# A change to a kernel

A Trainium2 kernel in raw Bass. Each change is traced through the code before it is run; then its result is given, and at the end why.

## The inputs

The reference program's inputs, by name, type and shape:

~~~text
x: float32 [8, 256, 256]
ctx_1024: float32 [8, 77, 256]
L0_attn_mem: float32 [64, 256]
L0_attn_wq: float32 [256, 256]
L0_attn_wk: float32 [256, 256]
L0_attn_wv: float32 [256, 256]
L0_attn_wo: float32 [256, 256]
L0_attn_w1: float32 [1024, 256]
L0_attn_b1: float32 [1024]
L0_attn_w2: float32 [256, 1024]
L0_attn_b2: float32 [256]
L0_attn_lin1: float32 [256, 256]
L0_attn_lin2: float32 [256, 256]
L0_attn_alpha: float32 []
L0_attn_theta: float32 []
L0_xattn_Wq: float32 [256, 256]
L0_xattn_bq: float32 [256]
L0_xattn_Wk: float32 [256, 256]
L0_xattn_bk: float32 [256]
L0_xattn_Wv: float32 [256, 256]
L0_xattn_bv: float32 [256]
L0_xattn_Wo: float32 [256, 256]
L0_xattn_bo: float32 [256]
L0_ffn_router_w: float32 [256, 8]
L0_ffn_router_b: float32 [8]
L0_ffn_routed_w1: float32 [8, 256, 128]
L0_ffn_routed_w3: float32 [8, 256, 128]
L0_ffn_routed_w2: float32 [8, 128, 256]
L0_ffn_shared_w1: float32 [2, 256, 128]
L0_ffn_shared_w3: float32 [2, 256, 128]
L0_ffn_shared_w2: float32 [2, 128, 256]
L1_attn_q_proj: float32 [16, 256, 16]
L1_attn_k_proj: float32 [16, 256, 16]
L1_attn_v_proj: float32 [16, 256, 16]
L1_attn_q_bias: float32 [16, 1, 16]
L1_attn_k_bias: float32 [16, 1, 16]
L1_attn_v_bias: float32 [16, 1, 16]
L1_attn_ln1_g: float32 [256]
L1_attn_ln1_b: float32 [256]
L1_attn_ln2_g: float32 [256]
L1_attn_ln2_b: float32 [256]
L1_attn_ff1_w: float32 [256, 512]
L1_attn_ff1_b: float32 [512]
L1_attn_ff2_w: float32 [512, 256]
L1_attn_ff2_b: float32 [256]
L1_xattn_Wq1: float32 [16, 256, 16]
L1_xattn_bq1: float32 [16, 16]
L1_xattn_Wk1: float32 [16, 256, 16]
L1_xattn_bk1: float32 [16, 16]
L1_xattn_Wv1: float32 [16, 256, 16]
L1_xattn_bv1: float32 [16, 16]
L1_xattn_Wo1: float32 [256, 256]
L1_xattn_bo1: float32 [256]
L1_xattn_Wq2: float32 [16, 256, 16]
L1_xattn_bq2: float32 [16, 16]
L1_xattn_Wk2: float32 [16, 256, 16]
L1_xattn_bk2: float32 [16, 16]
L1_xattn_Wv2: float32 [16, 256, 16]
L1_xattn_bv2: float32 [16, 16]
L1_xattn_Wo2: float32 [256, 256]
L1_xattn_bo2: float32 [256]
L1_ffn_kernel: bfloat16 [256, 256]
L1_ffn_input_scale: float32 [1]
L1_ffn_kernel_scale: float32 [1]
L1_ffn_bias: bfloat16 [256]
L2_attn_w_qkv: float32 [192, 256]
L2_attn_w_out: float32 [256, 64]
L2_xattn_Wq: float32 [256, 256]
L2_xattn_bq: float32 [256]
L2_xattn_Wk: float32 [256, 256]
L2_xattn_bk: float32 [256]
L2_xattn_Wv: float32 [256, 256]
L2_xattn_bv: float32 [256]
L2_xattn_Wo: float32 [256, 256]
L2_xattn_bo: float32 [256]
L2_ffn_gamma_x: float32 [256]
L2_ffn_gamma_slot: float32 [256]
L2_ffn_slot_embeds: float32 [8, 128, 256]
L2_ffn_w1: float32 [256, 1024]
L2_ffn_w2: float32 [1024, 256]
L3_attn_Wa: float32 [256, 256]
L3_attn_ba: float32 [256]
L3_attn_Wb: float32 [256, 256]
L3_attn_bb: float32 [256]
L3_attn_Wc: float32 [256, 256]
L3_attn_bc: float32 [256]
L3_attn_gamma: float32 [256]
L3_attn_beta: float32 [256]
L3_attn_h0: float32 [1, 256]
L3_xattn_fm_w: float32 [16, 16]
L3_xattn_fm_b: float32 [16]
L3_xattn_fc_w: float32 [256, 512]
L3_xattn_fc_b: float32 [256]
L3_ffn_cn_w1: float32 [256, 256]
L3_ffn_cn_b1: float32 [256]
L3_ffn_cn_w2: float32 [256, 128]
L3_ffn_cn_b2: float32 [128]
L3_ffn_cn_w3: float32 [128, 64]
L3_ffn_cn_b3: float32 [64]
L3_ffn_cn_w4: float32 [64, 1]
L3_ffn_cn_b4: float32 [1]
L3_ffn_gc_w1: float32 [256, 128]
L3_ffn_gc_b1: float32 [128]
L3_ffn_gc_w2: float32 [128, 64]
L3_ffn_gc_b2: float32 [64]
L3_ffn_gc_w3: float32 [64, 1]
L3_ffn_gc_b3: float32 [1]
L3_ffn_adaptive_range: float32 [1]
~~~

## The kernel

This version passes the check below. Parts that the changes do not touch are left out, as marked.

~~~python
from contextlib import ExitStack
import concourse.bass as bass
from concourse import mybir
F32 = mybir.dt.float32
BF16 = mybir.dt.bfloat16
U32 = mybir.dt.uint32
I32 = mybir.dt.int32
ALU = mybir.AluOpType
ACT = mybir.ActivationFunctionType
AX = mybir.AxisListType.X
P = 128
B, SEQ, D = 8, 256, 256
# ... lines 13 to 59 left out
COLS = [("L0_attn_b1", 8), ("L0_xattn_bq", KC), ("L0_xattn_bk", KC), ("L1_attn_bq", KC), ("L1_attn_bk", KC),
# ... lines 61 to 64 left out
        ("L3_ffn_cb3", 1), ("L3_ffn_gb1", 1), ("L3_ffn_gb2", 1), ("sign", 1), ("mean", 1), ("one", 1), ("halves", 2),
# ... lines 66 to 72 left out
    at, out = 0, {}
# ... lines 74 to 95 left out
class Signals:
    def __init__(self, pool, stage, trips, lanes, ahead=(), **per):
        self.stage, self.trips, self.lanes, self.per = stage, trips, lanes, per
        at = {n: pool.called(stage, n) for n in per}
        self.sems = {n: pool.lanes(at[n], lanes) for n in per}
        self.before = [(sem, value) for n in ("done", "zT") if n in pool.sems
                       for sem, value in zip(pool.sems[n], pool.raised[n]) if value]
        self.base = {n: list(pool.raised[at[n]]) for n in per}
# ... lines 104 to 109 left out
    def at(self, name, lane, trip, n):
        k = self.per[name]
        assert n <= k, (self.stage, name, n, k)
        return self.sems[name][lane], trip * k + (self.base[name][lane] + n)
# ... lines 114 to 126 left out
    def __init__(self, tensor, size, at=0):
        self.tensor, self.size, self.at = tensor, size, at
# ... lines 129 to 158 left out
    at, n = k.pack[stage][name]
# ... lines 160 to 162 left out
    at, n = k.rows[stage][name]
    return k.rowslot[stage][0:1, at:at + n]
def spread_of(k, stage, name):
    at, n = k.spread[stage][name]
    return k.slot[stage][:, at:at + n]
def col_of(k, name, c=0, parts=P):
    at, _ = k.colpos[name]
# ... lines 170 to 173 left out
def mask_of(k, name):
    at, n = k.maskpos[name]
    return k.masks[:, at:at + n]
# ... lines 177 to 181 left out
    for _ in range(3):
# ... lines 183 to 216 left out
    of = lambda t: k.stats[:, 6 * (SPARE + t):6 * (SPARE + t + 1)]
# ... lines 218 to 261 left out
def products(k, out, pairs, row=None, start=True):
# ... lines 263 to 265 left out
    if row is not None:
        ins = k.nc.tensor.matmul(out, k.ones[0:1, 0:out.shape[0]], row, start=False, stop=True)
# ... lines 268 to 272 left out
def zT_tensor(k, pe, sig, trip, bufs, at=1):
# ... lines 274 to 276 left out
def zT_scalar(k, act, sig, trip, bufs, at=1):
# ... lines 278 to 284 left out
    for _ in range(lanes):
# ... lines 286 to 299 left out
        per.update(z=1, zT_ps=1, zT=1, k_ps=1, k=1)
# ... lines 301 to 310 left out
def after(eng, s, u, name, i=1):
# ... lines 312 to 317 left out
def hide_later(k, out, mask):
    k.nc.tensor.matmul(out, k.identb[:, :], mask, start=True, stop=False, skip_group_check=True)
def pair_scores_tensor(k, pe, s, u, before, r):
# ... lines 321 to 328 left out
    if u.a.wide:
        for j in range(4):
            for i in range(4):
                ins = k.nc.tensor.matmul(k.ps[:, HI + i, j * CTX:(j + 1) * CTX],
                                         s.qT[u.at][group(i), j, r * P:(r + 1) * P], s.kT[u.at][group(i), j, :],
                                         start=True, stop=True, skip_group_check=True)
    elif not u.a.causal:
        for c in range(KC):
            for i in range(4):
                ins = k.nc.tensor.matmul(k.ps[:, HI + i, c * 2 * CTX:(c + 1) * 2 * CTX],
                                         qT[group(i), c, r * P:(r + 1) * P], kT[group(i), c, :], start=True,
                                         stop=True, skip_group_check=True)
    elif r == 0:
        for i in range(4):
            hide_later(k, k.ps[:, HI + i, :], mask_of(k, "self"))
        for c in range(KC):
            for i in range(4):
                ins = k.nc.tensor.matmul(k.ps[:, HI + i, c * SEQ:(c + 1) * SEQ], qT[group(i), c, 0:P],
                                         cut(kT[group(i), c, :], half=2)[:, :, 0:P], start=False, stop=True,
                                         skip_group_check=True)
    else:
        for i in range(4):
            hide_later(k, cut(k.ps[:, HI + i, :], slot=4)[:, 1::2, :], mask_of(k, "self")[:, 0:2 * P])
        for i in range(4):
            ins = k.nc.tensor.matmul(k.ps[:, HI + i, :], qT[group(i), r - 1, P:2 * P], kT[group(i), r - 1, :],
                                     start=False, stop=True, skip_group_check=True)
# ... lines 355 to 377 left out
def turn_tops_tensor(k, pe, s, u, b, at=0):
    after(pe, s, u, "part", 4)
    out = k.ps[:, b, at:at + P].bitcast(BF16)
    for t in (0, 1):
        ins = k.nc.tensor.transpose(out[:, t * P:(t + 1) * P], s.parts[:, t].rearrange("p i r -> p (i r)"),
                                    k.identb[:, :])
    ins.then_inc(*s.sig.up(u.a.p + "mT_ps"))
def turn_tops_scalar(k, act, s, u, b, at=0):
    after(act, s, u, "mT_ps")
    k.nc.scalar.activation(s.mT, k.ps[:, b, at:at + P].bitcast(BF16), ACT.Copy).then_inc(*s.sig.up(u.a.p + "mT"))
def turned_pair(k, s, u, c, q, keys, at, fresh):
    n = q.stop - q.start
    for ab in (0, 1):
        j, out = 2 * c + ab, slice(at + ab * n, at + (ab + 1) * n)
        for i in range(4):
            k.nc.tensor.matmul(k.ps[0:u.a.nk, HI + i, out], k.pick[group(i), j * P:j * P + u.a.nk], s.mT[group(i), q],
                               start=fresh, stop=False, skip_group_check=True)
# ... lines 395 to 398 left out
        for i in range(4):
            ins = k.nc.tensor.matmul(k.ps[0:u.a.nk, HI + i, out], kT[group(i)], qT[group(i)], start=False, stop=True,
                                     skip_group_check=True)
# ... lines 402 to 430 left out
def pair_outputs_tensor(k, pe, s, u, before, c):
# ... lines 432 to 434 left out
    for j in (2 * c, 2 * c + 1):
        at = j % 2 * SEQ
        for i in range(4):
            ins = k.nc.tensor.matmul(k.ps[PAD * i:PAD * i + u.a.vw, LO + c, at:at + SEQ], v[0:nk, 0, 4 * j + i, :],
                                     s.prob[0:nk, i, j * SEQ:(j + 1) * SEQ], start=True, stop=not u.a.causal,
                                     skip_group_check=True)
        if u.a.causal:
            for i in range(4):
                ins = k.nc.tensor.matmul(k.ps[PAD * i:PAD * i + VW, LO + c, at + P:at + SEQ], v[:, 1, 4 * j + i, :],
                                         s.prob1[:, i, j * P:(j + 1) * P], start=False, stop=True,
                                         skip_group_check=True)
# ... lines 446 to 564 left out
    at = lambda i: steps[i] if 0 <= i < len(steps) else None
# ... lines 566 to 578 left out
        now, last, older, soon, _ = neighbours(s.steps, p)
# ... lines 580 to 624 left out
        now, last, _, soon, _ = neighbours(s.steps, p)
# ... lines 626 to 647 left out
        now, last, _, soon, later = neighbours(s.steps, p)
# ... lines 649 to 739 left out
def fp8_products_tensor(k, pe, s, u, before, b=2):
# ... lines 741 to 790 left out
    s.ready = Signals(k.signals, st, 1, 1, f_prep=27, f_kernel=1)
    k.stats_ready["L1_ffn"] = s.sig.at("stats", 0, B - 1, 1)
    return s
def L1_xattn_tensor(k, pe, s):
    enter(k, pe, s.sig)
    first = s.steps[0]
    quant, _, _ = fp8_times(s)
# ... lines 798 to 801 left out
    ends, one = len(s.steps) - 1, s.ahead
    for p in range(ends + 1):
        now, last, older, soon, _ = neighbours(s.steps, p)
# ... lines 805 to 808 left out
        if p == ends:
            pe.wait_ge(*one.sig.at("qk", 0, 0, 1))
# ... lines 811 to 830 left out
        if now:
            if soon and soon.a.causal:
                after(pe, s, soon, "zT")
            if p in quant:
                experts(pe, s, quant[p], "zT")
            turn_tops_tensor(k, pe, s, now, 3)
            turned_scores_tensor(k, pe, s, now, 0)
        if p == ends:
            step_z_tensor(k, pe, one, 1, 3)
        if soon and soon.a.causal:
            own_v_tensor(k, pe, s, soon, 2)
            query_tensor(k, s, soon, s.zT, 3)
        elif soon:
            if last:
                after(pe, s, last, "o")
                after(pe, s, soon, "kv")
                turn_tensor(k, s.o, k.ps[:, 2, :]).then_inc(*s.sig.up(last.a.p + "oT_ps"))
            pe.wait_ge(*s.sig.at("hT", 0, soon.n, 1))
            query_tensor(k, s, soon, s.hT[soon.n % 2], 3)
        if now:
            turned_scores_tensor(k, pe, s, now, 1)
        if p == ends:
            step_qk_tensor(k, pe, one, 1, 3)
            experts(pe, s, quant[p - 1], "scaled")
        if last and (soon is None or soon.a.causal):
            after(pe, s, last, "o")
            after(pe, s, soon, "kv")
            turn_tensor(k, s.o, k.ps[:, 2, :]).then_inc(*s.sig.up(last.a.p + "oT_ps"))
        if now and not now.a.causal:
            pair_outputs_tensor(k, pe, s, now, last, 0)
        if p == ends - 1:
            after(pe, s, soon, "q")
            step_z_tensor(k, pe, one, 0, 3)
        if last:
            after(pe, s, last, "oT")
        if last and last.a.causal:
            for c in range(KC):
                ins = proj_feature(k, k.ps[:, 2, c * SEQ:(c + 1) * SEQ], w_of(k, s.stage, "wo1", KC), s.oT, c * P, P)
            ins.then_inc(*s.sig.up("hT_ps"))
        elif last:
            token_out_tensor(k, s, s.oT, w_of(k, s.stage, "wo2", KC), 2).then_inc(*s.sig.up("out_ps"))
        if now and now.a.causal:
            turned_scores_tensor(k, pe, s, now, 2)
        if p == ends - 1:
            pe.wait_ge(*k.loaded["L2_attn"])
            step_qk_tensor(k, pe, one, 0, 3)
        if p == ends:
            pe.wait_ge(*one.sig.at("qk", 0, 1, 1))
            step_v_tensor(k, pe, one, 0, 3)
            pair_outputs_tensor(k, pe, s, now, last, 1)
        if p in quant:
            fp8_products_tensor(k, pe, s, quant[p], last)
        if now and now.a.causal:
            pair_outputs_tensor(k, pe, s, now, last, 0)
def turned_mean_scalar(k, act, s, u, b):
    after(act, s, u, "oT_ps")
    k.nc.scalar.activation(flat(s.oT), k.ps[:, b, :], ACT.Copy).then_inc(*s.sig.up(u.a.p + "oT"))
def L1_xattn_scalar(k, act, s):
    enter(k, act, s.sig)
    turned_z_scalar(k, act, s, s.steps[0], 3)
    query_scalar(k, act, s, s.steps[0], 3)
    quant, _, _ = fp8_times(s)
    ends, one = len(s.steps) - 1, s.ahead
    for p in range(ends + 1):
        now, last, _, soon, _ = neighbours(s.steps, p)
        if last:
            pair_raw_scalar(k, act, s, last, 1)
        if p == ends:
            fp8_scaled_scalar(k, act, s, quant[p - 1])
        if p in quant:
            fp8_turn_scalar(k, act, s, quant[p])
        if soon and soon.a.causal:
            turned_z_scalar(k, act, s, soon, 3)
        if now:
            turn_tops_scalar(k, act, s, now, 3)
            turned_probs_scalar(k, act, s, now, 0)
        if p == ends:
            step_z_scalar(k, act, one, 1, 3)
        if soon:
            query_scalar(k, act, s, soon, 3)
# ... lines 911 to 921 stand in the diff
            pair_raw_scalar(k, act, s, now, 0)
        if p == ends - 1:
            step_z_scalar(k, act, one, 0, 3)
            step_qk_scalar(k, act, one, 0, 3)
        if p == ends:
            step_v_scalar(k, act, one, 0, 3)
            pair_raw_scalar(k, act, s, now, 1)
            fp8_scaled_scalar(k, act, s, quant[p])
        if last and last.a.causal:
            act.wait_ge(*s.sig.at("hT_ps", 0, last.n, 1))
            for c in range(KC):
                ins = k.nc.scalar.activation(s.hT[last.n % 2][:, c, :], k.ps[:, 2, c * SEQ:(c + 1) * SEQ],
                                             ACT.Identity, bias=col_of(k, "L1_xattn_bo1", c))
            ins.then_inc(*s.sig.up("hT"))
        if now and now.a.causal:
            if last and last.a.causal:
                turned_probs_scalar(k, act, s, now, 2)
            pair_raw_scalar(k, act, s, now, 0)
def L1_xattn_vector(k, dve, s):
    enter(k, dve, s.sig)
    constants_vector(k, s)
    norms_vector(k, dve, s.norms)
    own = [u for u in s.steps if u.a.causal]
    turned_z_vector(k, dve, s, own[0], None)
    own_k_vector(k, dve, s, own[0], 2)
    own_v_vector(k, dve, s, own[0], 2)
    turned_z_vector(k, dve, s, own[1], own[0])
    quant, early, late = fp8_times(s)
    prep = Chain(dve, s.ready, 0, 0, "f_prep")
    ends, one = len(s.steps) - 1, s.ahead
    for p in range(ends + 1):
        now, last, _, soon, later = neighbours(s.steps, p)
        if now:
            pair_tops_vector(k, dve, s, now, 0)
        if p in quant and p < ends:
            ch = Chain(dve, s.sig, 0, quant[p].n, "f_step")
            fp8_over_vector(k, dve, s, quant[p], ch)
        if now:
            pair_tops_vector(k, dve, s, now, 1)
        if soon and not soon.a.causal:
            context_kv_vector(k, dve, s, soon, 2)
        if now and now.a.causal:
            if soon.a.causal:
                own_k_vector(k, dve, s, soon, 2)
            pair_tops_vector(k, dve, s, now, 2)
        if now:
            split_tops_vector(k, dve, s, now)
        if p == ends:
            for t in (0, 1):
                step_z_vector(k, dve, one, 1, t)
        if soon and soon.a.causal:
            if not now.a.causal:
                own_k_vector(k, dve, s, soon, 2)
        if last:
            mean_vector(k, dve, s, last)
        if soon and soon.a.causal:
            own_v_vector(k, dve, s, soon, 2)
        if later and later.a.causal:
            turned_z_vector(k, dve, s, later, own[later.n - 1])
        if p in early:
            for i in range(10):
                expert_norm_vector(k, dve, s, early[p], i)
        if p == ends:
            for i in range(5):
                step_bound_vector(k, dve, one, 0, i)
            for i in range(5):
                step_split_vector(k, dve, one, 0, i)
            ch = Chain(dve, s.sig, 0, quant[p].n, "f_step")
            fp8_over_vector(k, dve, s, quant[p], ch)
        if p in quant:
            round_first_vector(k, ch.link, s.f.u, s.f.power, s.f.near)
        if last and p < ends:
            after(dve, s, last, "oT_ps")
            k.nc.vector.tensor_copy(flat(s.oT), k.ps[:, 2, :]).then_inc(*s.sig.up(last.a.p + "oT"))
        if p in early:
            for i in range(10, 13):
                expert_norm_vector(k, dve, s, early[p], i)
            expert_z_vector(k, dve, s, early[p])
        if 2 <= p <= 4:
            fp8_kernel_vector(k, s, prep, p - 2)
# ... lines 1002 to 1012 left out
        if p == ends - 2:
            norms_part_vector(k, dve, one.norms, 0)
            for t in (0, 1):
                step_z_vector(k, dve, one, 0, t)
            k.nc.vector.tensor_scalar(one.seen, mask_of(k, "keyC")[:, 0:P], 0.0, BIG, ALU.is_ge, ALU.mult)\
                .then_inc(*one.ready.up("seen"))
# ... lines 1019 to 1053 left out
def all_scores_tensor(k, pe, s, u, t):
    for c in range(KC):
        for i in range(4):
            ins = k.nc.tensor.matmul(k.ps[:, HI + i, c * 2 * CTX:(c + 1) * 2 * CTX],
                                     s.qT[u.at][group(i), c, t * P:(t + 1) * P], s.kT[u.at][group(i), c, :], start=True,
                                     stop=True, skip_group_check=True)
# ... lines 1060 to 1085 left out
def kept_scores_tensor(k, pe, s, u, r):
# ... lines 1087 to 1092 left out
    for ab in (0, 1):
        j, at = 2 * r + ab, ab * SEQ
        for i in range(4):
            mm(k.ps[0:CTX, HI + i, at:at + SEQ], k.pick[group(i), j * P:j * P + CTX], s.mT[group(i), :], start=True,
               stop=False, skip_group_check=True)
        for t in (0, 1):
            for i in range(4):
                mm(k.ps[0:CTX, HI + i, at + t * P:at + (t + 1) * P], s.drop[t][:, i, j * CTX:(j + 1) * CTX], s.minus,
                   start=False, stop=False, skip_group_check=True)
        for i in range(4):
            ins = mm(k.ps[0:CTX, HI + i, at:at + SEQ], s.kT[u.at][group(i), r, ab * CTX:(ab + 1) * CTX],
                     s.qT[u.at][group(i), r, :], start=False, stop=True, skip_group_check=True)
# ... lines 1105 to 1126 left out
        at = 2 * u.n + t
# ... lines 1128 to 1160 left out
def expert_down_tensor(k, pe, s, u, g):
    w2 = w_of(k, "L0_ffn", "w2", E_ALL)
    experts(pe, s, u, "aT", g + 1)
    for t in (0, 1):
        for e in (0, 1):
            ins = k.nc.tensor.matmul(k.ps[:, 3, t * D:(t + 1) * D], s.f.aT[g % 2][:, e, t * P:(t + 1) * P],
                                     w2[:, 2 * g + e, :], start=(g, t, e) == (0, 0, 0),
                                     stop=(g, e) == (PAIRS_E - 1, 1), skip_group_check=True)
# ... lines 1169 to 1184 left out
        now, last, older, soon, _ = neighbours(s.steps, n)
# ... lines 1186 to 1231 left out
def expert_hidden_scalar(k, act, s, u, j):
# ... lines 1233 to 1241 left out
    k.nc.scalar.activation(f.th[i], f.th[i], ACT.Identity, bias=col_of(k, "one"))
# ... lines 1243 to 1256 left out
def L0_selected_scalar(k, act, s):
# ... lines 1258 to 1260 left out
    a(s.minus, k.identb[:, :], ACT.Copy, scale=-1.0)
# ... lines 1262 to 1269 left out
        now, last, _, soon, _ = neighbours(s.steps, n)
# ... lines 1271 to 1397 left out
    _, last, older, _, _ = neighbours(s.steps, n)
# ... lines 1399 to 1410 left out
    if last and at in GATES_AT:
# ... lines 1412 to 1418 left out
    at, _ = k.colpos["L0_xattn_bk"]
    halves, _ = k.colpos["halves"]
# ... lines 1421 to 1453 left out
    for at in range(256):
# ... lines 1455 to 1471 left out
        now, last, _, soon, later = neighbours(s.steps, n)
# ... lines 1473 to 1563 left out
        now, last, older, soon, _ = neighbours(s.steps, p)
# ... lines 1565 to 1610 left out
        now, last, older, soon, _ = neighbours(s.steps, p)
# ... lines 1612 to 1639 left out
    own_v_vector(k, dve, s, first, 2)
    for p in range(B + 2):
        now, last, older, soon, later = neighbours(s.steps, p)
        if now:
            for r in range(3):
                pair_tops_vector(k, dve, s, now, r)
            split_tops_vector(k, dve, s, now)
        if soon:
            own_k_vector(k, dve, s, soon, 3)
        if last:
            mean_vector(k, dve, s, last)
        if soon:
            own_v_vector(k, dve, s, soon, 3)
        if last:
            inner_norm_vector(k, dve, s, last)
        if later:
            turned_z_vector(k, dve, s, later, None)
        if p >= 3:
            outer_norm_vector(k, dve, s, s.steps[p - 3])
        if older:
            outer_sum_vector(k, dve, s, older, 2)
    outer_norm_vector(k, dve, s, s.steps[B - 1])
def L1_attn_gpsimd(k, pool, s):
    enter(k, pool, s.sig)
    for u in s.steps:
        bias_gpsimd(k, pool, s, u.n, "z", "ln2_b")
        pool.wait_ge(*s.sig.at("x1", 0, u.n, 1))
        if u.n >= 2:
            pool.wait_ge(*s.sig.at("sum", 0, u.n - 2, 1))
        k.nc.gpsimd.tensor_tensor(s.x1b[u.n % 2], s.x1[u.n % 2],
                                  spread_of(k, s.stage, "ff2b").unsqueeze(1).broadcast_to([P, 2, D]), ALU.add)\
            .then_inc(*s.sig.up("x1b"))
GROUPS = NH1 // 4
PARTS = 3
PAIRS = PARTS * PARTS
ROWS_DMAS = 2 * PAIRS + PARTS
LAG, PROBS = 3, 5
def width_one_plan(k):
    st = "L2_attn"
    c, low, mid = (Carve(k.arena, k.arena_size, at) for at in (UPPER, 0, HALF))
    two = (0, 1)
    s = Bag(stage=st, z=c.take(2, D), zT=[c.take(KC, SEQ) for _ in two], parts=c.take(PARTS, 3, SEQ, dt=BF16),
            qkm=c.take(3, SEQ), rest=c.take(3, SEQ), v=[c.take(2, NH1) for _ in two], seen=c.take(P),
            krows=[c.take(16, SEQ, dt=BF16) for _ in two],
            prob=[u.take(4 * (SEQ + P)) for u in (low, low, low, low, mid)], v1=low.take(2, NH1, PAD),
            blank=[u.take(8 * SEQ) for u in (c, low)], raw=low.take(SEQ), o=low.take(2, NH1), rec=mid.take(2, NH1),
            oT=mid.take(SEQ), norms=norms_plan(k, st, TILES // 2))
    s.qrows = [rows.bitcast(BF16).rearrange("p (h q) -> p h q", h=16) for rows in s.blank]
    assert low.at <= HALF, low.at
    s.kmax, s.kmin = s.rest[:, 0, :], s.rest[:, 1, :]
    s.sig = Signals(k.signals, st, B, 1, z=1, zT_ps=1, zT=1, qk_ps=1, qk=1, v_ps=1, v=1, put=2, parts=PARTS, s_ps=GROUPS,
                    prob=GROUPS, first=GROUPS, second=GROUPS, pv=GROUPS, raw=1, back_ps=1, rec=1, o=1, oT_ps=1, oT=1,
                    out_ps=1, done=1, stats=1, split=5)
    s.ready = Signals(k.signals, st, 1, 1, ones=1, seen=1, zeros=1, values=1, blank=1)
    s.moved = Signals(k.signals, st, B, 1, rows=ROWS_DMAS * 16)
    k.stats_ready[st] = s.sig.at("stats", 0, B - 1, 1)
    return s
def tail_bank(n):
    return 1 if n == B else window_bank(n)
def window_bank(n):
    return 6 + (n + 1) % 2
def rows_of_part(k, s, eng, n, i, queues):
    rows = s.moved.sems["rows"][0]
    part, qrows, krows = s.parts[0:NH1, i], s.qrows[n % 2], s.krows[n % 2]
    eng.wait_ge(*s.sig.at("parts", 0, n, i + 1))
    for j in range(PARTS):
        if "k" in queues:
            eng.dma_start(krows[PARTS * i + j:P:PAD, :, :], part[:, 1, :]).then_inc(rows, 16)
        if "q" in queues:
            eng.dma_start(qrows[PARTS * j + i:P:PAD, :, :], part[:, 0, :]).then_inc(rows, 16)
    if "q" in queues:
        eng.dma_start(qrows[PAIRS + i:P:PAD, :, :], part[:, 2, :]).then_inc(rows, 16)
def L2_attn_sync(k, sp, s, first, last):
    for n in range(first, last):
        if n < 2:
            sp.wait_ge(*s.ready.at("ones", 0, 0, 1))
        else:
            sp.wait_ge(*s.sig.at("s_ps", 0, n - 2, GROUPS))
        if n == 1:
            sp.wait_ge(*s.ready.at("blank", 0, 0, 1))
# ... lines 1720 to 1734 stand in the diff
        mm(k.ps[:, base + u // 2, u % 2 * SEQ:(u % 2 + 1) * SEQ], kk[:, 0:P], q, start=True, stop=True,
           skip_group_check=True)
        ins = mm(k.ps[:, base + 2, u * P:(u + 1) * P], kk[:, P:SEQ], q[:, P:SEQ], start=True, stop=True,
                 skip_group_check=True)
    ins.then_inc(*s.sig.up("s_ps"))
def group_prob_scalar(k, act, s, n, g):
    at = n * GROUPS + g
    act.wait_ge(*s.sig.at("s_ps", 0, n, g + 1))
    if at >= PROBS:
        act.wait_ge(*s.sig.at("pv", 0, (at - PROBS) // GROUPS, (at - PROBS) % GROUPS + 1))
    base = 3 * ((g + 1) % 2)
    k.nc.scalar.activation(s.prob[at % PROBS], k.ps[:, base:base + 3, :].rearrange("p b f -> p (b f)"), ACT.Exp,
                           scale=NH1 ** -0.5).then_inc(*s.sig.up("prob"))
def group_first_vector(k, dve, s, n, g):
    prob = s.prob[(n * GROUPS + g) % PROBS]
    dve.wait_ge(*s.sig.at("prob", 0, n, g + 1))
    diag = prob[:, 0:4 * SEQ].rearrange("p (u f q) -> p u f q", f=2, q=P)[:, :, 0, :]
    k.nc.vector.tensor_tensor(diag, diag, s.seen.unsqueeze(1).broadcast_to([P, 4, P]), ALU.min)\
        .then_inc(*s.sig.up("first"))
def group_second_gpsimd(k, pool, s, n, g):
    prob = s.prob[(n * GROUPS + g) % PROBS]
    pool.wait_ge(*s.sig.at("prob", 0, n, g + 1))
    diag = cut(prob[:, 4 * SEQ:], u=4)
    k.nc.gpsimd.affine_select(diag, diag, [[0, 4], [1, P]], ALU.is_ge, 0.0, base=0, channel_multiplier=-1)\
        .then_inc(*s.sig.up("second"))
def group_values_tensor(k, pe, s, n, g):
    mm, v1, prob, b = k.nc.tensor.matmul, s.v1, s.prob[(n * GROUPS + g) % PROBS], 6 + n % 2
    if g % 8 == 0:
        pe.wait_ge(*s.sig.at("put", 0, n, 1 + g // 8))
    if g == 0 and n + 1 < B:
        pe.wait_ge(*s.sig.at("qk", 0, n + 1, 1))
    if g == 0 and n >= 2:
        pe.wait_ge(*s.sig.at("done", 0, n - 2, 1))
    pe.wait_ge(*s.sig.at("first", 0, n, g + 1))
    for u in range(4):
        mm(k.ps[group(u), b, 0:SEQ], v1[:, 0, 16 * u + g, :], prob[:, u * SEQ:(u + 1) * SEQ], start=g == 0, stop=False,
           skip_group_check=True)
    pe.wait_ge(*s.sig.at("second", 0, n, g + 1))
    for u in range(4):
        ins = mm(k.ps[group(u), b, P:SEQ], v1[:, 1, 16 * u + g, :], prob[:, 4 * SEQ + u * P:4 * SEQ + (u + 1) * P],
                 start=False, stop=g == GROUPS - 1, skip_group_check=True)
    ins.then_inc(*s.sig.up("pv"))
def step_z_tensor(k, pe, s, n, b):
    pe.wait_ge(*s.sig.at("z", 0, n, 1))
    if n >= 2:
        pe.wait_ge(*s.sig.at("v", 0, n - 1, 1))
    turn_tensor(k, s.z, k.ps[:, b, :]).then_inc(*s.sig.up("zT_ps"))
def step_qk_tensor(k, pe, s, n, b):
    pe.wait_ge(*s.sig.at("zT", 0, n, 1))
    for i in (0, 1):
        ins = proj_feature(k, k.ps[0:NH1, b, i * SEQ:(i + 1) * SEQ], w_of(k, s.stage, "wqkv", KC), s.zT[n % 2],
                           i * NH1, NH1)
    ins.then_inc(*s.sig.up("qk_ps"))
def step_v_tensor(k, pe, s, n, b):
    pe.wait_ge(*s.sig.at("zT", 0, n, 1))
    for t in (0, 1):
        ins = proj_token(k, k.ps[:, b, t * NH1:(t + 1) * NH1], s.zT[n % 2], t * P,
                         w_of(k, s.stage, "wqkv", KC)[:, :, 2 * NH1:3 * NH1])
    ins.then_inc(*s.sig.up("v_ps"))
def sums_back_tensor(k, pe, s, n, b):
    pe.wait_ge(*s.sig.at("raw", 0, n, 1))
    for t in (0, 1):
        ins = k.nc.tensor.transpose(k.ps[:, b, t * P:(t + 1) * P], s.raw[:, t * P:(t + 1) * P], k.ident[:, :])
    ins.then_inc(*s.sig.up("back_ps"))
def means_turn_tensor(k, pe, s, n, b):
    pe.wait_ge(*s.sig.at("o", 0, n, 1))
    for t in (0, 1):
        ins = k.nc.tensor.transpose(k.ps[0:NH1, b, t * P:(t + 1) * P], s.o[:, t, :], k.ident[:, :])
    ins.then_inc(*s.sig.up("oT_ps"))
def means_out_tensor(k, pe, s, n, b):
    pe.wait_ge(*s.sig.at("oT", 0, n, 1))
    for t in (0, 1):
        ins = products(k, k.ps[:, b, t * D:(t + 1) * D],
                       [(s.oT[0:NH1, t * P:(t + 1) * P], w_of(k, s.stage, "wout")[0:NH1, :])])
    ins.then_inc(*s.sig.up("out_ps"))
def opening_tensor(k, pe, s, x, n, g):
    older, left = x.steps[-2], x.steps[-1]
    if n == 0:
        if g == 0:
            pair_back_tensor(k, pe, x, left, 6)
# ... lines 1815 to 1830 left out
        if g == 15:
            pe.wait_ge(*s.sig.at("qk", 0, 2, 1))
# ... lines 1833 to 1845 left out
def L2_attn_tensor(k, pe, s):
    x, left = s.behind, s.behind.steps[-1]
    for n in range(B + 1):
        b, last, soon = window_bank(n), n - 1, n + 2
        for g in range(GROUPS):
# ... lines 1851 to 1874 left out
            if g == 10 and n:
                if soon < B:
                    pe.wait_ge(*s.sig.at("qk", 0, soon, 1))
# ... lines 1878 to 1891 left out
def step_qk_scalar(k, act, s, n, b):
    act.wait_ge(*s.sig.at("qk_ps", 0, n, 1))
    if n:
        act.wait_ge(*s.sig.at("parts", 0, n - 1, PARTS))
    k.nc.scalar.activation(s.qkm[0:NH1, 0:2, :], cut(k.ps[0:NH1, b, :], c=2), ACT.Copy).then_inc(*s.sig.up("qk"))
# ... lines 1897 to 1950 left out
    at = 2 * n + t
# ... lines 1952 to 1955 left out
def step_qk_vector(k, dve, s, n, b):
    v = k.nc.vector
    dve.wait_ge(*s.sig.at("qk_ps", 0, n, 1))
    if n:
        dve.wait_ge(*s.sig.at("parts", 0, n - 1, PARTS))
    v.tensor_copy(s.qkm[0:NH1, 0:2, :], cut(k.ps[0:NH1, b, :], c=2)).then_inc(*s.sig.up("qk"))
def step_bound_vector(k, dve, s, n, i):
# ... lines 1963 to 1965 left out
    if i == 0:
        dve.wait_ge(*s.sig.at("qk", 0, n, 1))
# ... lines 1968 to 2001 left out
    at = v1.rearrange("p t (u g) e -> p t u (g e)", u=4)
# ... lines 2003 to 2156 left out
    at = 2 * n + t
# ... lines 2158 to 2169 left out
def one_rows_gpsimd(k, s):
# ... lines 2171 to 2173 left out
    p.memset(s.krows[1], 1.0).then_inc(*s.ready.up("ones"))
# ... lines 2175 to 2195 left out
def memory_plan(k):
    c = Carve(k.arena, k.arena_size)
    front, back = k.xs[:, 0:SPARE, :], k.xs[:, SPARE + TILES:, :]
    s = Bag(stage="L0_attn", norms=norms_plan(k, "L0_attn"), zT_all=c.take(KC, B * SEQ + MEM),
            z=[c.take(2, D) for _ in (0, 1)], z_mem=c.take(D), swa_all=c.take(TILES + 1, D), w1=c.take(KC, HID),
            w2=c.take(HID // P, D), b1=c.take(HID // P), b2=c.take(D), b2_all=c.take(D), e_sum=c.take(D),
            keep=c.take(1), minus=c.take(1), ones=c.take(P), bias_rows=c.take(HID + D, dt=BF16),
# ... lines 2203 to 2214 left out
    c.at = start
# ... lines 2216 to 2227 left out
    s.update = sig(1, db_ps=1, db=2)
# ... lines 2229 to 2232 left out
    s.units = [Bag(sig=s.w, n=n, rows=P, base=0, kT=s.kT, v=s.v) for n in range(B)]
    s.mem = Bag(sig=s.wm, n=0, rows=MEM, base=4, kT=s.kT_mem, v=s.v_mem)
# ... lines 2235 to 2244 left out
def window_scores_view(k, s, u, t):
    nk = sum(n for _, _, n, _ in window_keys(s, u, t))
    s_ps = k.ps[0:u.rows, u.base:u.base + 2, :].rearrange("p b (c f) -> p (b c) f", c=2)[:, :, 0:nk]
# ... lines 2248 to 2255 left out
def window_qk_tensor(k, pe, s, u):
    zT, b = zT_at(s, u), u.base
# ... lines 2258 to 2268 left out
def window_v_tensor(k, pe, s, u):
    zT, wv = zT_at(s, u), w_of(k, "L0_attn", "wv", KC)
    for t in range(1 if u is s.mem else 2):
        ins = products(k, k.ps[0:u.rows, u.base + 3, t * D:(t + 1) * D],
                       [(zT[:, c, t * P:t * P + u.rows], wv[:, c, :]) for c in range(KC)])
    ins.then_inc(*u.sig.up("v_ps"))
def window_scores_tensor(k, pe, s, u, t):
# ... lines 2276 to 2282 left out
    for i in (0, 1):
        k.nc.tensor.matmul(cut(k.ps[0:u.rows, u.base + i, :], c=2)[:, :, 0:nk], k.identb[:, 0:u.rows], cut(mask, c=2),
                           start=True, stop=False, skip_group_check=True)
    for c in (0, 1):
        at = c * SEQ
        for kT, cols, n, _ in window_keys(s, u, t):
            for i in (0, 1):
                half = slice(SD_ * i, SD_ * (i + 1))
                ins = k.nc.tensor.matmul(k.ps[0:u.rows, u.base + i, at:at + n], s.qT[half, c, q], kT[half, c, cols],
                                         start=False, stop=True, skip_group_check=True)
            at += n
    ins.then_inc(*u.sig.up("s_ps"))
def window_probs_tensor(k, pe, s, u, t):
# ... lines 2296 to 2301 left out
    b = u.base + (0 if t else 2)
# ... lines 2303 to 2311 left out
def window_probs_scalar(k, act, s, u, t):
    b = u.base + (0 if t else 2)
# ... lines 2314 to 2316 left out
    for kb, (_, _, nk, _) in enumerate(window_keys(s, u, t)):
# ... lines 2318 to 2320 left out
def window_outputs_tensor(k, pe, s, u, t):
    late(pe, u, "probT", t + 1)
    b = u.base + 2 + t
# ... lines 2324 to 2331 left out
def window_oT_tensor(k, pe, s, u):
# ... lines 2333 to 2335 left out
    for c in range(KC):
        for t in range(tiles):
            at = (2 * c + t) * P
            ins = k.nc.tensor.transpose(k.ps[:, u.base, at:at + u.rows], s.o[0:u.rows, t, c * P:(c + 1) * P],
                                        k.ident[0:u.rows, 0:u.rows])
    ins.then_inc(*u.sig.up("oT_ps"))
def window_out_tensor(k, pe, s, u):
    late(pe, u, "oT")
    for t in range(1 if u is s.mem else 2):
        ins = products(k, k.ps[0:u.rows, u.base + 1, t * D:(t + 1) * D],
# ... lines 2346 to 2350 left out
def window_q_scalar(k, act, s, u):
    n = zT_at(s, u).shape[2]
    late(act, u, "q_ps")
    k.nc.scalar.activation(s.qT[:, :, 0:n], cut(k.ps[:, u.base + 1, :], c=KC)[:, :, 0:n], ACT.Copy)\
        .then_inc(*u.sig.up("q"))
def window_exp_scalar(k, act, s, u, t):
    _, s_sb = window_scores_view(k, s, u, t)
    late(act, u, "s_sb", t + 1)
    k.nc.scalar.activation(s_sb, s_sb, ACT.Exp, scale=SD_ ** -0.5).then_inc(*u.sig.up("prob"))
def window_oT_scalar(k, act, s, u):
    tiles = 1 if u is s.mem else 2
    late(act, u, "oT_ps")
    src = k.ps[:, u.base, :].rearrange("p (c t q) -> p c t q", c=KC, t=2)[:, :, 0:tiles, 0:u.rows]
    dst = s.oT.rearrange("p c (t q) -> p c t q", t=2)[:, :, 0:tiles, 0:u.rows]
    k.nc.scalar.activation(dst, src, ACT.Copy).then_inc(*u.sig.up("oT"))
def window_swa_scalar(k, act, s, u):
    at, n = (TILES, 1) if u is s.mem else (2 * u.n, 2)
    late(act, u, "swa_ps")
    k.nc.scalar.activation(s.swa_all[0:u.rows, at:at + n, :], cut(k.ps[0:u.rows, u.base + 1, 0:n * D], t=n), ACT.Copy)\
# ... lines 2370 to 2378 left out
def window_kv_vector(k, dve, s, u):
    v, n = k.nc.vector, zT_at(s, u).shape[2]
    late(dve, u, "k_ps")
    v.tensor_copy(u.kT, cut(k.ps[:, u.base + 2, :], c=KC)[:, :, 0:n]).then_inc(*u.sig.up("k"))
    late(dve, u, "v_ps")
    tiles = u.v.shape[1]
    v.tensor_copy(u.v[0:u.rows, :, :, 0:SD_],
                  k.ps[0:u.rows, u.base + 3, 0:tiles * D].rearrange("p (t h e) -> p t h e", t=tiles, h=SH))\
# ... lines 2387 to 2398 left out
def window_o_vector(k, dve, s, u, t):
    v, rec = k.nc.vector, s.rec[0:u.rows, t, :]
    late(dve, u, "o_ps", t + 1)
    o_ps = cut(k.ps[0:u.rows, u.base + 2 + t, 0:SH * SVW], h=SH)
# ... lines 2403 to 2465 left out
    c, at = j // 2, slice(j % 2 * 512, (j % 2 + 1) * 512)
# ... lines 2467 to 2581 left out
def L0_attn_tensor(k, pe, s):
# ... lines 2583 to 2642 left out
    for c in range(HID // P):
        k.nc.tensor.matmul(k.ps[:, 0, c:c + 1], s.g_sum[:, c * P:(c + 1) * P], col_of(k, "one"), start=True, stop=True,
                           skip_group_check=True)
    k.nc.tensor.matmul(k.ps[:, 1, 0:D], s.ones, s.e_sum, start=True, stop=True).then_inc(*s.update.up("db_ps"))
# ... lines 2647 to 2740 left out
def L0_attn_vector(k, dve, s, x_loaded, const_loaded, n_const):
# ... lines 2742 to 2744 left out
    v.memset(s.ones, 1.0)
# ... lines 2746 to 2801 left out
    at, n = k.colpos["L0_attn_b1"]
# ... lines 2803 to 2839 left out
def slots_plan(k):
# ... lines 2841 to 2848 left out
    g = Bag(st=c.take(2, 6), mv=c.take(2, 2), var=c.take(2), rstd=c.take(2), t=c.take(2), z=c.take(2, D), zn=c.take(2, D),
            zT=c.take(KC, SEQ), a=c.take(KC, SEQ), b=c.take(KC, SEQ), c=c.take(KC, SEQ), prod=c.take(KC, SEQ),
            sum=c.take(KC, SEQ), ones=c.take(SEQ))
# ... lines 2852 to 2876 left out
def embeds_vector(k, dve, s, part):
    buf, v = s.buf, k.nc.vector
    if part == 0:
# ... lines 2880 to 2882 left out
        v.memset(s.g.ones, 1.0)
# ... lines 2884 to 3192 left out
def scan_sums_vector(k, dve, s, n, ch, part):
    v, g = k.nc.vector, s.g
    if part == 0:
        dve.wait_ge(*s.sig.at("g_a", 0, n, 1))
        for c in range(KC):
            ins = v.tensor_tensor_scan(g.prod[:, c, :], g.a[:, c, :], g.ones, 1.0, ALU.mult, ALU.mult)
# ... lines 3199 to 3201 left out
    else:
        dve.wait_ge(*s.sig.at("g_b", 0, n, 1))
        ch.link(v.tensor_tensor(flat(g.a), flat(g.b), flat(g.a), ALU.mult))
        for c in range(KC):
            ins = v.tensor_tensor_scan(g.sum[:, c, :], g.a[:, c, :], g.ones, 0.0, ALU.add, ALU.mult)
# ... lines 3207 to 3303 left out
    s.ready = Signals(k.signals, st, 1, 1, early_signed=1, early_zeros=1)
# ... lines 3305 to 3315 left out
def features_q_tensor(k, s, u, b):
    wf = w_of(k, s.stage, "wf", 4)
    for c in range(4):
        half = slice(c % 2 * 64, (c % 2 + 1) * 64)
        ins = k.nc.tensor.matmul(k.ps[:, b + c % 2, c // 2 * SEQ:(c // 2 + 1) * SEQ], wf[half, c, :],
                                 s.zT[half, c // 2, :], start=True, stop=True, skip_group_check=True)
    ins.then_inc(*s.sig.up("q_ps"))
def features_sums_tensor(k, s, u, b):
    for j in range(4):
        for i in range(4):
            ins = k.nc.tensor.matmul(k.ps[group(i), b, 0:SEQ], s.pick_sum[0:CTX, j, :],
                                     s.prob[0:CTX, i, j * SEQ:(j + 1) * SEQ], start=j == 0, stop=j == 3,
                                     skip_group_check=True)
# ... lines 3329 to 3372 left out
        now, last, older, soon, _ = neighbours(s.steps, p)
# ... lines 3374 to 3435 left out
        now, last, _, soon, _ = neighbours(s.steps, p)
# ... lines 3437 to 3483 left out
        now, last, _, soon, later = neighbours(s.steps, p)
# ... lines 3485 to 3525 left out
def coupling_plan(k):
    st = "L3_ffn"
    c = Carve(k.arena, k.arena_size, LAST)
    s = Bag(stage=st, norms=norms_plan(k, st, READY), z=[c.take(4, D) for _ in range(DUOS)],
            oT=[c.take(KC, DUO) for _ in range(DUOS)], h1=[c.take(KC, DUO) for _ in (0, 1)], h2=c.take(DUO),
            h3=c.take(DUO), th=c.take(DUO), c=c.take(2, SEQ), turn=[c.take(KC, SEQ) for _ in (0, 1)],
            sums=c.take(KC, B), g1=c.take(B), g2=c.take(B), gf=c.take(B), base=c.take(B), cn4=c.take(P), gc3=c.take(P),
            half_b=c.take(2), range_=c.take(2), tenth=c.take(1))
    s.sig = Signals(k.signals, st, B, 1, back_ps=1, done=1, stored=16)
    s.ready = Signals(k.signals, st, 1, 1, early_consts=1, g_ps=3, g=3, base=1)
# ... lines 3536 to 3694 left out
def twist_vector(k, dve, s, u, h):
    v, p = k.nc.vector, u % DUOS
    at, coupling, turn = slice(h * SEQ, (h + 1) * SEQ), s.c[:, h, :], s.turn[h]
# ... lines 3698 to 3701 left out
    v.tensor_scalar(coupling, s.th[:, at], s.range_[:, 1:2], s.base[:, 2 * p + h:2 * p + h + 1], ALU.mult, ALU.add)\
# ... lines 3703 to 3728 left out
def L3_ffn_vector(k, dve, s):
# ... lines 3730 to 3740 left out
    v.tensor_scalar(s.base, s.gf, s.range_[:, 0:1], s.tenth[:, 0:1], ALU.mult, ALU.add).then_inc(*s.ready.up("base"))
    dve.wait_ge(*s.ready.at("base", 0, 0, 1))
# ... lines 3743 to 3750 left out
def store_sync(k, sp, s, out):
    for n in range(B):
        sp.wait_ge(*s.sig.at("done", 0, n, 1))
        sp.dma_start(out[2 * n:2 * n + 2, :, :].rearrange("t p d -> p t d"), x_at(k, n)).then_inc(s.sig.sems["stored"][0], 16)
    sp.wait_ge(*s.sig.at("stored", 0, B - 1, 16))
STEPS = dict(slots_prep=13, L2_ffn=16)
def build(nc, a):
    ctx = ExitStack()
    with ctx:
# ... lines 3760 to 3787 left out
        k.ident, k.identb = sb("ident", [P, P]), sb("identb", [P, P], BF16)
        k.pick = sb("pick", [P, 4 * P], BF16)
        k.maskpos, n = places(MASKS)
        k.masks = sb("masks", [P, n], BF16)
# ... lines 3792 to 3794 left out
        k.ones = sb("ones", [1, SEQ])
# ... lines 3796 to 3798 left out
        k.arena = sb("arena", [P, ARENA])
        k.ps = ctx.enter_context(nc.psum_tensor("ps", [P, 8, 512], F32))
# ... lines 3801 to 3834 left out
        constants = [(k.ctxT, "ctxT"), (k.ident, "ident"), (k.identb, "identb"), (k.pick, "pick"), (k.masks, "masks"), (k.cols, "cols"),
                     (k.ones, "ones"), (k.fp8_kernel_t, "fp8_kernel")]
# ... lines 3837 to 3840 left out
        def _(sp):
            def load(st):
                i = STAGES.index(st)
                if st in AT:
                    sp.wait_ge(*k.loaded[STAGES[i - 2]])
                elif i >= 2:
                    for sem, value in ends[STAGES[i - 2]]:
                        sp.wait_ge(sem, value)
                n, m, _ = sizes[st]
                sem, _ = k.loaded[st]
                if n:
                    sp.dma_start(k.slot[st][:, AT.get(st, 0):AT.get(st, 0) + n], a["w_" + st][:, :]).then_inc(sem, 16)
                if m:
                    sp.dma_start(k.rowslot[st][0:1, row_start[st]:row_start[st] + m], a["r_" + st][:, :])\
                        .then_inc(sem, 16)
                for name in SPREAD.get(st, []):
                    sp.dma_start(spread_of(k, st, name), a[st + "_" + name].unsqueeze(0).broadcast_to([P, D]))\
                        .then_inc(sem, 16)
            sp.dma_start(k.xs[:, SPARE:SPARE + TILES, :], a["x"].rearrange("t p d -> p t d")).then_inc(x_loaded, 16)
            load("L0_attn")
            sp.dma_start(first.zT_all[:, :, B * SEQ:B * SEQ + MEM], a["memT"].rearrange("(c p) t -> p c t", p=P))\
                .then_inc(k.mem_loaded, 16)
            sp.dma_start(first.z_mem[0:MEM, :], a["mem"][:, :]).then_inc(k.mem_loaded, 16)
            sp.dma_start(first.b12[0:3, :], a["b12"].unsqueeze(0).broadcast_to([3, HID + D])).then_inc(k.mem_loaded, 16)
            sp.dma_start(first.b2_all, a["b12"][HID:HID + D].unsqueeze(0).broadcast_to([P, D]))\
                .then_inc(k.mem_loaded, 16)
            for tile, name in constants:
                dst = tile[:, :, :] if name == "ctxT" else tile[:, :]
                src = a[name].rearrange("(c p) t -> p c t", p=P) if name == "ctxT" else a[name][:, :]
                sp.dma_start(dst, src).then_inc(const_loaded, 16)
            sp.dma_start(k.scalars[:, :], a["scalars"].broadcast_to([P, len(SCALARS)])).then_inc(const_loaded, 16)
            sp.dma_start(k.fp8_bias, a["fp8_bias"].unsqueeze(0).broadcast_to([P, D])).then_inc(const_loaded, 16)
            for i, st in enumerate(STAGES):
                if st == "L2_attn":
                    L2_attn_sync(k, sp, s[st], 0, 3)
                if i + 1 < len(STAGES):
                    load(STAGES[i + 1])
                if st == "L2_attn":
                    L2_attn_sync(k, sp, s[st], 3, B)
            store_sync(k, sp, s["L3_ffn"], a["out"])
# ... lines 3881 to 3926 left out
def layouts(i):
# ... lines 3928 to 4006 left out
    c = {"L0_attn_b1": col(i["L0_attn_b1"]), "L1_attn_bq": pair_col(i["L1_attn_q_bias"]),
# ... lines 4008 to 4012 left out
         "one": np.ones((P, 1))}
# ... lines 4014 to 4036 left out
    a["identb"] = np.eye(P).astype(bf16)
    a["ones"] = np.ones((1, SEQ), f32)
    r, q = np.arange(P)[:, None], np.arange(P)[None, :]
    seen, all_, m = q <= r, np.ones((P, P), bool), np.arange(MEM)[None, :]
# ... lines 4041 to 4043 left out
    a["masks"] = np.where(mask, 0.0, -1e30).astype(bf16)
# ... lines 4045 to 4057 left out
~~~

## The check

Each version is built for the chip and then run in the instruction-level simulator with its race detector on. The run must end, and the outputs must be finite and agree with the reference within bounds. A version can fail by a data race, a semaphore race, a deadlock, NaN or inf, wrong values, a read of memory that it has not written, or a refusal by the build. The simulator fills memory that was never written with NaN and refuses most reads of bytes that still belong to an earlier tile.

## Change 1, to the kernel above

~~~diff
--- before.py
+++ after.py
@@ -911,11 +911,9 @@
         if now:
             turned_probs_scalar(k, act, s, now, 1)
         if p == ends:
-            act.wait_ge(*one.ready.at("ones", 0, 0, 1))
-            for i in range(PARTS):
-                rows_of_part(k, one, act, 0, i, "q")
             turned_mean_scalar(k, act, s, last, 2)
             step_qk_scalar(k, act, one, 1, 3)
+            rows_of_part(k, one, act, 0, PARTS - 1, "q")
         if now and now.a.causal and not (last and last.a.causal):
             turned_probs_scalar(k, act, s, now, 2)
         if now and not now.a.causal:
@@ -1720,15 +1718,23 @@
         if n:
             sp.wait_ge(*s.moved.at("rows", 0, n - 1, ROWS_DMAS * 16))
         for i in range(PARTS):
-            rows_of_part(k, s, sp, n, i, "qk" if n else "k")
+            rows_of_part(k, s, sp, n, i, "qk" if n or i < PARTS - 1 else "k")
+def fill_tensor(k, b, n):
+    for _ in range(n):
+        k.nc.tensor.matmul(k.ps[:, b, :], k.identb[:, :], k.masks[:, 0:512], start=True, stop=True,
+                           skip_group_check=True)
 def group_scores_tensor(k, pe, s, n, g):
     mm, r, base = k.nc.tensor.matmul, g // 4, 3 * ((g + 1) % 2)
+    if n == 0 and g == 0:
+        fill_tensor(k, base, 10)
     if g == 0:
         pe.wait_ge(*s.moved.at("rows", 0, n, ROWS_DMAS * 16))
     if g >= 2:
         pe.wait_ge(*s.sig.at("prob", 0, n, g - 1))
     elif n:
         pe.wait_ge(*s.sig.at("prob", 0, n - 1, GROUPS - 1 + g))
+    if n < 2:
+        fill_tensor(k, base, 1)
     for u in range(4):
         hh = g % 4 * 4 + u
         q, kk = (ap[n % 2][group(r), hh, :] for ap in (s.qrows, s.krows))
~~~

### Trace

1. Hunks in order.
 - L1_xattn_scalar, `p == ends`: removes the wait on `one.ready` `"ones"` and three `rows_of_part(..., "q")` calls. Adds one call for part 2 after `step_qk_scalar(k, act, one, 1, 3)`. Touches `parts`, `qrows[0]`, `moved.rows`, `sig.parts`.
 - L2_attn_sync: the queue choice becomes `"qk" if n or i < PARTS - 1 else "k"`.
 - New `fill_tensor(k, b, n)`: n matmuls of `identb` by `k.masks[:, 0:512]` into bank b.
 - group_scores_tensor: ten fills at (n, g) = (0, 0) before the `rows` wait, and one fill per group for n < 2 after the waits, all in bank `base` (3 or 0).

2. Count of `rows` for n = 0. `ROWS_DMAS = 2 * PAIRS + PARTS` = 21, so the target is 336.
 - SP, parts 0 and 1: three K, three Q and one bound row each, 14 DMAs. SP, part 2: three K. ACT, part 2: three Q and `qrows[PAIRS + i:P:PAD]`, 4 DMAs.
 - The sum is 14 + 3 + 4 = 21, each adding 16, so 336 is reached exactly. For n = 1 and n = 7 SP issues all 21 as before.
 - No later trip can add early, because SP has `sp.wait_ge(*s.moved.at("rows", 0, n - 1, ROWS_DMAS * 16))`. The count closes.

3. Destinations for n = 0. Q rows are `PARTS * j + i`: part 0 gives 0, 3, 6, part 1 gives 1, 4, 7, part 2 gives 2, 5, 8. Bound rows are 9, 10, 11. Each occurs once at stride `PAD`, so the two queues write disjoint partitions of `qrows[0]`. The Trainium skill's DMA page says that only a semaphore orders DMAs, and here none has to be ordered against another.

4. Can the later ACT position close a cycle?
 - `step_qk_scalar(one, 1)` waits `qk_ps` for n = 1 and `parts` (0, 0, PARTS), that is 3. Both waits existed before. The PE sends `qk_ps` from `step_qk_tensor(k, pe, one, 1, 3)`, ahead of its wait on `qk` (1).
 - The DVE makes part 3 in its `step_split_vector` loop at `p == ends`. Its inputs are the qk copy of n = 0, done on ACT at `p == ends - 1`, and hidden bound steps.
 - The following `rows_of_part` waits again for `parts` 3, already met. Nothing ACT must do for that value lies behind the new call.
 - SP waits `ones`, then parts 1, 2, 3, and needs nothing new from ACT. The PE needs `rows` only in the L2 stage. No cycle shows.

5. Source bytes. `rows_of_part` keeps `eng.wait_ge(*s.sig.at("parts", 0, n, i + 1))` on whichever engine issues, so SP sees parts 1 and 2 before reading them and ACT sees 3. The reuse of `s.parts` by the split for n = 1 is in omitted lines. The 336 total that can guard it still covers both queues.

6. The removed `ones` wait. For SP it is present: `if n < 2: sp.wait_ge(*s.ready.at("ones", 0, 0, 1))`. ACT now has none of its own ahead of four DMAs into `qrows[0]`.
 - `qrows` are views of `s.blank`, and `one_rows_gpsimd` ends with `p.memset(s.krows[1], 1.0).then_inc(*s.ready.up("ones"))`. Its three earlier lines are left out. They may clear `blank[0]`, and then the ACT DMA must follow that clear.
 - Is there another path? ACT follows DVE's part 3, which follows the norms, z and qk of sample 0. Whether DVE or ACT has by then waited on a later GpSimd result depends on the omitted GpSimd body and the `step_bound_vector` lines.
 - If the clears are issued early on Pool and a later Pool result feeds those chains, its completion covers them: the GPSIMD page has each core take its instructions in turn and completion needs all eight. The printed lines neither prove nor refute that path. This is an open point, a possible data race.

7. Fill operands. `identb` is [128, 128] BF16 and `masks[:, 0:512]` is BF16. The `"self"` mask is added to a whole 512-column bank, so the tensor has at least 512 columns. The output is 512 fp32 in one bank, within the limit on the PSUM page. Both tensors are loaded constants already used by the L1_xattn PE code. Values are 0 and about -1e30, finite in fp32, with no inf or NaN.

8. Do fills leak into scores? The bank `base` is then written by u = 0 and u = 1, `u % 2 * SEQ` giving columns 0:256 and 256:512, both `start=True`. All 512 columns are overwritten, and `first_mm` overwrites whatever the bits say. Matmuls complete in program order, so the filler is gone before `s_ps` rises.

9. Do per-group fills meet an ACT read? For g >= 2 the wait is `prob` (n, g - 1), the exp of group g - 2, which used the same base. For n = 1, g = 0 and 1 it is `prob` (0, 15) and (0, 16), the last users of bases 3 and 0. The fill stands after these waits, where the score matmuls already wrote the same bank. Closed for g = 2, for n = 1 and for the last group.

10. The ten early fills in bank 3 precede the `rows` wait. Who used bank 3 last?
 - `step_qk_tensor(one, 1, 3)` is read by ACT, and the PE waits `one.sig` `qk` (1) before `step_v_tensor(one, 0, 3)`. All earlier ACT reads of bank 3 are before that copy.
 - The remaining reader is `step_v_scalar(one, 0, 3)`. Did the `rows` wait order it formerly? The old ACT DMAs stood before `step_v_scalar`, and SP waits only on `ones` and `parts`. So `rows` never covered this read.
 - The old group 0 scores wrote bank 3 after no wait inside the function but `rows`. Their order after the v copy must therefore come from a PE wait before the call, in omitted lines. Such a wait also precedes the fills.

11. Group 1 of n = 0 has no `prob` wait, and its fill goes to bank 0 after group 0's `rows` wait, exactly where scores write bank 0. The new `rows` is reached later on ACT, after `turned_mean_scalar` and the second qk copy. Banks 6 and 7 are not filled.

12. Weighing. Counts, destinations, parts waits, fill operands and overwrites all hold, and no deadlock appears. The riskiest new access is the ACT write of `qrows[0]` without `ones`. A race there is possible and not shown, since it needs the clear to have no other ordering to ACT. The early fill is second, and it rests on the PE order that the old bank 3 scores needed. The forecast is a pass, with a data race as the main alternative.

Verdict before the run: it passes the check (chance of passing: 69 in 100).

### Result

The version failed with a data race.

~~~text
RaceCondition: Single-core race (core 0)
WRITE(arena) without proper synchronization with prior op WRITE(arena) which is Pool instruction #308, but this WRITE is only synchronized with Pool instructions through #305. The current op is SDMA packets on HWDGE queue of Activation (qActDynamicHW) engines 0,1,2,3 (#0 on engine 0).
Prior Instruction I-1026 :  PL Memset out=[dt.float32@arena_set+26569:[[28640, 128], [1, 2048]]] mode=Const constant=0 
Current Instruction I-18820 : ACT DMACopy wait:S[parts_of_L2_attn_0]>=3 out=[dt.bfloat16@arena_set+167698:[[1832960, 4], [256, 16], [1, 256]]] in=[dt.bfloat16@arena_set+40338:[[57280, 64], [1, 1], [1, 256]]] queue=qActDynamicHW mode=Copy oob_is_err=True cce_op=AluOpType.bypass single_packet=False ant_dge_precooked=False  update:S[rows_of_L2_attn_0]+=16
~~~

## Trying a fix

Step 6 left this open: the ACT DMA, part 2 into `qrows[0]` from partition 2, overwrites Pool memset #308, but is ordered only through Pool #305; `parts` 3 does not cover the clear. A repair must restore the `ones` wait on ACT ahead of the moved call.

~~~diff
--- before.py
+++ after.py
@@ -914,4 +914,5 @@
             turned_mean_scalar(k, act, s, last, 2)
             step_qk_scalar(k, act, one, 1, 3)
+            act.wait_ge(*one.ready.at("ones", 0, 0, 1))
             rows_of_part(k, one, act, 0, PARTS - 1, "q")
         if now and now.a.causal and not (last and last.a.causal):
~~~

The same wait stood ahead of all ACT row DMAs in the passing kernel, so it orders the four remaining ones after the clear. It now stands later on ACT, so it should add no cycle, and the count stays at 336. The remaining risk is a fault that this race hid, above all the ten early fills in bank 3, whose order after the copy of v rests on left-out lines. A pass is likely. Chance of passing: 82 in 100.

The patched version passed the check.

The run confirms that the `ones` wait closes the race, with every other line of the change kept; the patched version was not run on a chip. The patch cures the fault. It gives up only the removal of that wait; the move of the call and the split of the queues stay. The wait could also stand earlier on ACT, as before `turned_mean_scalar`. Restoring it on ACT is not the only repair, though the try says "must": SP already waits for `ones`, so part 2's Q rows could also be issued by SP, which would give up the split and was not run. The fills passed the check with the rest, but the lines that order the ten early ones after the copy of v are left out, so the printed code alone does not show that order.

## Why change 1 failed

Two writes to the same bytes need an order; the rule comes from the message. Before the change, ACT's own `ones` wait gave it. By the Trainium skill's GPSIMD page, a Pool instruction completes only when all eight cores have done their share, and each core takes its instructions in turn, so `ones` on the `krows[1]` memset covers an earlier clear. The line of the clear is left out; the message shows it as a memset of 2048 fp32 elements (`8 * SEQ`) in each partition, from the offset where `qrows[0]` starts, and the pass bears out that `ones` covers it. On a chip a late memset could zero fresh Q rows; how likely that timing is was not run.

The trace in hindsight. Step 6 found the right place and then left it "an open point". It let an unprinted chain (a "later Pool result feeds those chains") stand in for a printed wait that had been deleted, and step 12 called the race "possible and not shown" and forecast a pass.

The printed code pointed the other way. `s.qrows` are views of `s.blank`. For n = 1, SP waits for `blank` before it fills `qrows[1]`. For n = 0 the only Pool guard in the printed lines is `ones`, on SP and formerly on ACT. By the message, ACT's remaining waits, `parts` among them, reach Pool only through #305, short of the clear, #308.

Step 3 checked the destination only against the other DMAs, not against the earlier clear. The counts in step 2 hold. The bank 3 fills of step 10, left resting on unprinted waits, also stand in the patched version, so they were no second fault for the checker.

To carry over. When DMAs are split between two queues and a wait is dropped on one, check that each issuing engine is still ordered, by its own wait or through a chain of waits, after other engines' last writes and reads of the destination. The other queue's wait or the wait on the source data covers this only where such a chain runs through it.
